# A change to a kernel

A Trainium2 kernel in raw Bass. Each change is traced through the code before it is run; then its result is given, and at the end why.

## The inputs

From the reference program:

~~~python
kernel_name = 'mk_adaln_attn_ffn_d1_seqx_r8_0429c1'
~~~

The reference program's inputs, by name, type and shape:

~~~text
x: float32 [8, 128, 256]
cond_2048: float32 [8, 256]
L0_cond_rms_weight: float32 [256]
L0_cond_Wk: float32 [256, 256]
L0_cond_Wo: float32 [256, 256]
L0_cond_ln_gamma: float32 [256]
L0_cond_ln_beta: float32 [256]
L0_attn_Wq: float32 [256, 2048]
L0_attn_Wk: float32 [256, 2048]
L0_attn_Wv: float32 [256, 2048]
L0_attn_Wo: float32 [2048, 256]
L0_attn_lambda_init: float32 [16]
L0_cond2_W_ih: float32 [256, 768]
L0_cond2_W_hh: float32 [256, 768]
L0_cond2_b_ih: float32 [768]
L0_cond2_b_hh: float32 [768]
L0_ffn_gate_W_packed: int32 [2048, 128]
L0_ffn_gate_scales: float32 [2048, 8]
L0_ffn_up_W_packed: int32 [2048, 128]
L0_ffn_up_scales: float32 [2048, 8]
L0_ffn_down_W_packed: int32 [256, 1024]
L0_ffn_down_scales: float32 [256, 64]
~~~

## The kernel

This version passes the check below. Parts that the changes do not touch are left out, as marked.

~~~python
from contextlib import ExitStack
import numpy as np
import concourse.bass as bass
from concourse import mybir
F32 = mybir.dt.float32
BF16 = mybir.dt.bfloat16
I32 = mybir.dt.int32
ALU = mybir.AluOpType
ACT = mybir.ActivationFunctionType
AX = mybir.AxisListType.X
P = 128
B, T, D = 8, 128, 256
KT = D // P
NBLK = 8
BLK = T // NBLK
H = 16
HD = 128
HHD = HD // 2
SCALE = 1.0 / float(np.sqrt(HHD))
GB = 4
NG = B // GB
UNITS = NG * H
PAIRS = UNITS // 2
W4 = GB * T
MLP = 2048
MT = MLP // P
QB = 32
PK = 3 * P
NQ = 2 * PK // QB
GATES = 3 * D
STEPS = 16
CHUNKS = T // STEPS
HALF = STEPS // 2
TOK = STEPS * B
NJ = 4
MJ = MT // NJ
EPS_RMS = 1e-6
EPS_LN = 1e-6
MASKED = -1e30
GELU_A = 0.044715
GELU_C = 0.7978845608028654
def build(nc, x, cond, rms_weight, Wk_c, Wo_c, ln_gamma, ln_beta, Wq, Wk, Wv, Wo, lambda_init,
          W_ih, W_hh, b_ih, b_hh, gate_W, gate_s, up_W, up_s, down_W, down_s, out):
    ctx = ExitStack()
    with ctx:
        def sb(name, shape, dt=F32):
            return ctx.enter_context(nc.sbuf_tensor(name, shape, dt))
        def sem(name):
            return ctx.enter_context(nc.semaphore(name))
        bank = [ctx.enter_context(nc.psum_tensor(f"bank{i}", [P, 512], F32)) for i in range(8)]
        ident = sb("ident", [P, P])
        ident_h = sb("ident_h", [P, P], BF16)
        mask = sb("mask", [P, GB, T], BF16)
        block_of = sb("block_of", [P, NBLK])
        batch_of = sb("batch_of", [B, B, P])
        ones_row = sb("ones_row", [1, P])
        bias_pick = sb("bias_pick", [2, 3, HALF * B])
        x_sb = sb("x_sb", [P, B, D])
        xn = sb("xn", [P, B, D])
        wk_c = sb("wk_c", [P, KT, D])
# ... lines 61 to 63 left out
        gamma = sb("gamma", [P, KT])
        beta = sb("beta", [P, KT])
        rmsw_b = sb("rmsw_b", [B * NBLK, D])
        query_b = sb("query_b", [B * NBLK, D])
        wquery = sb("wquery", [B * NBLK, D])
        cond_sb = sb("cond_sb", [B, D])
        blocksT = sb("blocksT", [P, KT, B * NBLK])
        junk64 = sb("junk64", [B * NBLK, D])
        junk64a = sb("junk64a", [B * NBLK, D])
# ... lines 73 to 113 left out
        x2T = sb("x2T", [P, KT, T, B])
        packed = sb("packed", [P, 3, P], I32)
        scales = sb("scales", [P, NQ])
# ... lines 117 to 121 left out
        value = sb("value", [P, PK, 2])
        wscaled = sb("wscaled", [P, NQ, QB])
        wguT = sb("wguT", [P, 2 * KT, MLP])
        wdT = sb("wdT", [P, MT, D])
        wih = sb("wih", [P, KT, GATES])
        whh = sb("whh", [P, KT, GATES])
        biases = sb("biases", [2, GATES])
        ring = sb("ring", [P, KT, STEPS, B])
        hchunk = sb("hchunk", [P, KT, TOK])
        rz = sb("rz", [P, 2 * KT, B])
        n_g = sb("n_g", [P, KT, B])
        r_hn = sb("r_hn", [P, KT, B])
        n_pre = sb("n_pre", [P, KT, B])
        zc = sb("zc", [P, KT, B])
        zh = sb("zh", [P, KT, B])
        zn = sb("zn", [P, KT, B])
        g_sq = sb("g_sq", [P, 512])
        g_poly = sb("g_poly", [P, 512])
        g_arg = sb("g_arg", [P, 512])
        g_tanh = sb("g_tanh", [P, 512])
        g_lin = sb("g_lin", [P, 512])
        inter = [sb(f"inter{i}", [P, 512]) for i in range(2)]
        fin = sb("fin", [P, KT, B, STEPS])
        out_sb = sb("out_sb", [P, D])
        x_in = [sem(f"x_in{i}") for i in range(2)]
        wc_in, row_in, gru_in = sem("wc_in"), sem("row_in"), sem("gru_in")
        consts = sem("consts")
        pool_zero = sem("pool_zero")
        wcT_mm, wcT_ev_v, wcT_ev_a = sem("wcT_mm"), sem("wcT_ev_v"), sem("wcT_ev_a")
        blocks_mm, blocks_ev = sem("blocks_mm"), sem("blocks_ev")
        dot_done, h_ready = sem("dot_done"), sem("h_ready")
# ... lines 153 to 170 left out
        value_done, wscaled_done, deq_mm, deq_ev = sem("value_done"), sem("wscaled_done"), sem("deq_mm"), sem("deq_ev")
        y_ev = sem("y_ev")
        step_mm, rz_act, n_act = sem("step_mm"), sem("rz_act"), sem("n_act")
        rhn_done, npre_done, zc_done, zn_done = sem("rhn_done"), sem("npre_done"), sem("zc_done"), sem("zn_done")
        hchunk_done = sem("hchunk_done")
        gate_mm, up_mm, down_mm = sem("gate_mm"), sem("up_mm"), sem("down_mm")
        sq_done, poly_done, arg_done, tanh_done = sem("sq_done"), sem("poly_done"), sem("arg_done"), sem("tanh_done")
        lin_done, inter_done, fin_done = sem("lin_done"), sem("inter_done"), sem("fin_done")
        tr_mm, tr_ev, stored = sem("tr_mm"), sem("tr_ev"), sem("stored")
        def cols(b, n, k):
            return bank[b][:, 0:n * k].rearrange("p (n k) -> p n k", n=n)
        QB_, KB_, VB_, SB_, TO_, YB_ = 0, 1, 2, (3, 4), 5, (6, 7)
        GI_, GATE_, UP_, DOWN_, TR_ = (0, 1), (2, 3), (4, 5), 6, 7
        n_rows = 5
        block = ctx.enter_context(nc.Block())
        def attention(eng, step):
            for g in range(NG):
                first, last = g * H // 2, (g + 1) * H // 2 - 1
                for p in (first,):
                    for par in range(2):
                        step(p, 2 * p + par, par, g)
                with eng.Fori(first + 1, last) as p:
                    for par in range(2):
                        step(p, p * 2 + par, par, g)
                for par in range(2):
                    step(last, 2 * last + par, par, g)
        def chunks(eng, chunk):
            chunk(0, True, False, True)
            with eng.Fori(1, CHUNKS - 1) as c:
                chunk(c, True, True, True)
            chunk(CHUNKS - 1, True, True, False)
            chunk(CHUNKS, False, True, False)
        @block.sync
        def _(sp):
            x_src = x.rearrange("b t d -> t b d")
            for i in range(2):
                sp.dma_start(x_sb[:, i * GB:(i + 1) * GB, :], x_src[:, i * GB:(i + 1) * GB, :]).then_inc(x_in[i], 16)
            def load_wqkv(u, par, h):
                if not (isinstance(u, int) and u < 2):
                    sp.wait_ge(v_mm, u - 1)
                for i, w in enumerate((Wq, Wk, Wv)):
                    src = w.rearrange("(k p) n -> p k n", p=P)
                    sp.dma_start(wqkv[par][:, i, :, :], src[:, :, bass.ds(h * HD, HD)]).then_inc(wqkv_in[par], 16)
            def load_wo(u, par, h):
                if not (isinstance(u, int) and u < 2):
                    sp.wait_ge(wo_mm, u - 1)
                sp.dma_start(wo[par][:, :], Wo[bass.ds(h * HD, HD), :]).then_inc(wo_in[par], 16)
            def load_packed(p):
                if not (isinstance(p, int) and p < 1):
                    sp.wait_ge(wscaled_done, p)
                sp.dma_start(packed[:, 0, :], gate_W[bass.ds(p * P, P), :]).then_inc(packed_in, 16)
                sp.dma_start(packed[:, 1, :], up_W[bass.ds(p * P, P), :]).then_inc(packed_in, 16)
                sp.dma_start(packed[:, 2, :].rearrange("p (k m) -> p k m", k=KT),
                             down_W.rearrange("(k p) m -> p k m", p=P)[:, :, bass.ds(p * (P // 2), P // 2)]).then_inc(packed_in, 16)
                sp.dma_start(scales[:, 0:8], gate_s[bass.ds(p * P, P), :]).then_inc(packed_in, 16)
                sp.dma_start(scales[:, 8:16], up_s[bass.ds(p * P, P), :]).then_inc(packed_in, 16)
                sp.dma_start(scales[:, 16:24].rearrange("p (k m) -> p k m", k=KT),
                             down_s.rearrange("(k p) m -> p k m", p=P)[:, :, bass.ds(p * 4, 4)]).then_inc(packed_in, 16)
            load_wqkv(0, 0, 0)
            load_packed(0)
            sp.dma_start(wih[:, :, :], W_ih.rearrange("(k p) n -> p k n", p=P)).then_inc(gru_in, 16)
            sp.dma_start(whh[:, :, :], W_hh.rearrange("(k p) n -> p k n", p=P)).then_inc(gru_in, 16)
            sp.dma_start(biases[0:1, :], b_ih.rearrange("(a n) -> a n", a=1)).then_inc(gru_in, 16)
            sp.dma_start(biases[1:2, :], b_hh.rearrange("(a n) -> a n", a=1)).then_inc(gru_in, 16)
            def step(p, u, par, g):
                h = u - g * H
                if isinstance(u, int) and h == H - 1:
                    if g < NG - 1:
                        load_wqkv(u + 1, 1 - par, 0)
                else:
                    load_wqkv(u + 1, 1 - par, h + 1)
                load_wo(u, par, h)
                if par == 1 and not (isinstance(p, int) and p == PAIRS - 1):
                    load_packed(p + 1)
            attention(sp, step)
            def store(c, gru, mlp, more):
                if not mlp:
                    return
                sp.wait_ge(tr_ev, c)
                sp.dma_start(out[:, bass.ds((c - 1) * STEPS, STEPS), :],
                             out_sb[:, :]).then_inc(stored, 16)
            chunks(sp, store)
            sp.wait_ge(stored, 16 * CHUNKS)
        @block.gpsimd
        def _(pool):
            pool.memset(ident[:, :], 0.0).then_inc(pool_zero, 1)
            pool.memset(mask[:, :, :], 0.0).then_inc(pool_zero, 1)
            pool.memset(block_of[:, :], 1.0).then_inc(pool_zero, 1)
            pool.memset(batch_of[:, :, :], 0.0).then_inc(pool_zero, 1)
            pool.memset(bias_pick[:, :, :], 1.0).then_inc(pool_zero, 1)
            pool.memset(ones_row[:, :], 1.0).then_inc(consts, 1)
            pool.wait_ge(pool_zero, 5)
            pool.affine_select(out=ident[:, :], in_=ident[:, :], compare_op=ALU.not_equal, fill=1.0, base=0,
                               pattern=[[-1, P]], channel_multiplier=1).then_inc(pool_zero, 1)
            pool.affine_select(out=mask[:, :, :], in_=mask[:, :, :], compare_op=ALU.is_ge, fill=MASKED, base=0,
                               pattern=[[0, GB], [-1, T]], channel_multiplier=1).then_inc(consts, 1)
            pool.affine_select(out=block_of[:, :], in_=block_of[:, :], compare_op=ALU.is_ge, fill=0.0, base=0,
                               pattern=[[-BLK, NBLK]], channel_multiplier=1).then_inc(pool_zero, 1)
            pool.affine_select(out=batch_of[:, :, :], in_=batch_of[:, :, :], compare_op=ALU.not_equal, fill=1.0,
                               base=0, pattern=[[-1, B], [0, P]], channel_multiplier=1).then_inc(consts, 1)
            pool.affine_select(out=bias_pick[:, 1, :], in_=bias_pick[:, 1, :], compare_op=ALU.is_ge, fill=0.0,
                               base=0, pattern=[[0, HALF * B]], channel_multiplier=-1).then_inc(consts, 1)
            pool.affine_select(out=bias_pick[:, 2, :], in_=bias_pick[:, 2, :], compare_op=ALU.is_ge, fill=0.0,
                               base=-1, pattern=[[0, HALF * B]], channel_multiplier=1).then_inc(consts, 1)
            pool.wait_ge(pool_zero, 7)
            pool.tensor_copy(ident_h[:, :], ident[:, :]).then_inc(consts, 1)
            pool.affine_select(out=block_of[:, :], in_=block_of[:, :], compare_op=ALU.is_ge, fill=0.0,
                               base=BLK - 1, pattern=[[BLK, NBLK]], channel_multiplier=-1).then_inc(consts, 1)
        NCONST = 8
        @block.tensor
        def _(pe):
            pe.wait_ge(consts, NCONST - 1)
            pe.wait_ge(wc_in, 32)
            for i, (w, b) in enumerate(((wk_c, 0), (wo_c, 1))):
                dst = cols(b, KT, D)
# ... lines 286 to 293 left out
                for k in range(KT):
                    last = pe.matmul(blk[:, k, b, :], x_sb[:, b, k * P:(k + 1) * P], block_of[:, :],
                                     start=True, stop=True)
            pe.wait_ge(row_in, 16 * n_rows)
            h0 = bank[2][:, 256:256 + KT * B].rearrange("p (k b) -> p k b", k=KT)
            for k in range(KT):
                last = pe.transpose(h0[:, k, :], cond_sb[:, k * P:(k + 1) * P], ident[0:B, 0:B])
            last.then_inc(blocks_mm, 1)
            pe.wait_ge(blocks_ev, 1)
            pe.wait_ge(wcT_ev_v, 1)
# ... lines 304 to 414 left out
            attention(pe, step)
            project_out(UNITS - 1, 1, start=False, stop=True)
            turn_weights(PAIRS - 1)
            pe.wait_ge(gru_in, 80)
            pe.wait_ge(y_ev, NG)
            pe.wait_ge(deq_ev, 2 * PAIRS)
            def gates_in(half, t0):
                gi = bank[GI_[half]][:, :].rearrange("p (g c) -> p g c", g=8)
                for n, (gate, pick) in enumerate([(0, 0), (1, 0), (2, 0), (3, 0), (4, 2), (5, 2), (4, 1), (5, 1)]):
                    own = pick == 2
                    last = pe.matmul(gi[:, n, :], biases[:, gate * P:(gate + 1) * P], bias_pick[:, pick, :],
                                     start=(n == 0), stop=False, skip_group_check=True)
                    if own:
                        continue
                    for k in range(KT):
                        rhs = x2T[:, k, bass.ds(t0, HALF), :]
                        last = pe.matmul(gi[:, n, :], wih[:, k, gate * P:(gate + 1) * P],
                                         rhs, start=False, stop=(k == KT - 1),
                                         skip_group_check=True)
            def recur(s):
                gi = bank[GI_[s // HALF]][:, :].rearrange("p (g t b) -> p g t b", g=8, t=HALF)
                for gate in range(GATES // P):
                    for k in range(KT):
                        last = pe.matmul(gi[:, gate, s % HALF, :], whh[:, k, gate * P:(gate + 1) * P],
                                         ring[:, k, (s - 1) % STEPS, :], start=False, stop=(k == KT - 1),
                                         skip_group_check=True)
                last.then_inc(step_mm, 1)
            def hidden(f, j, up):
                if j == 0 and not up:
                    pe.wait_ge(hchunk_done, f + 1)
                if not up and not (isinstance(f, int) and f == 0 and j < 2):
                    pe.wait_ge(inter_done, f * MJ + max(j - 1, 0))
                dst = bank[(UP_ if up else GATE_)[j % 2]]
                for n in range(NJ):
                    m = NJ * j + n
                    for k in range(KT):
                        last = pe.matmul(dst[:, n * TOK:(n + 1) * TOK], wguT[:, (KT if up else 0) + k, m * P:(m + 1) * P],
                                         hchunk[:, k, :], start=(k == 0), stop=(k == KT - 1))
                last.then_inc(up_mm if up else gate_mm, 1)
# ... lines 454 to 461 left out
                                         inter[j % 2][:, n * TOK:(n + 1) * TOK], start=(m == 0 and o == 0),
                                         stop=(m == MT - 1), skip_group_check=True)
                last.then_inc(down_mm, 1)
            def turn_out(f):
                pe.wait_ge(fin_done, f + 1)
                if not (isinstance(f, int) and f == 0):
                    pe.wait_ge(tr_ev, f)
                for o in range(KT):
                    last = pe.transpose(bank[TR_][:, o * P:(o + 1) * P],
                                        fin[:, o, :, :].rearrange("p b t -> p (b t)"), ident[:, :])
                last.then_inc(tr_mm, 1)
            def chunk(c, gru, mlp, more):
                f = c - 1
                for s in range(STEPS):
                    if gru:
                        pe.wait_ge(h_ready, c * STEPS + (s + 1))
                        recur(s)
                        if s == 2:
                            gates_in(1, c * STEPS + HALF)
                        if s == 12 and more:
                            gates_in(0, c * STEPS + STEPS)
                    if mlp:
                        if s % 3 == 0 and s // 3 < MJ:
                            hidden(f, s // 3, False)
                        if s % 3 == 1 and s // 3 < MJ:
                            hidden(f, s // 3, True)
                        if s >= 5 and (s - 5) % 3 == 0:
                            down(f, (s - 5) // 3)
                if mlp:
                    turn_out(f)
            gates_in(0, 0)
            chunks(pe, chunk)
        @block.scalar
        def _(act):
            act.dma_start(wk_c[:, :, :], Wk_c.rearrange("(k p) n -> p k n", p=P)).then_inc(wc_in, 16)
            act.dma_start(wo_c[:, :, :], Wo_c.rearrange("(k p) n -> p k n", p=P)).then_inc(wc_in, 16)
            act.dma_start(rmsw_b[:, :], rms_weight.rearrange("(a n) -> a n", a=1).broadcast_to([B * NBLK, D])).then_inc(row_in, 16)
            act.dma_start(query_b[:, :], cond[1:2, :].broadcast_to([B * NBLK, D])).then_inc(row_in, 16)
            act.dma_start(cond_sb[:, :], cond).then_inc(row_in, 16)
            act.dma_start(lam[:, :], lambda_init.rearrange("(a n) -> a n", a=1).broadcast_to([P, H])).then_inc(row_in, 16)
            with nc.allow_non_contiguous_dma(reason="two short vectors onto partitions"):
                act.dma_start(gamma[:, :], ln_gamma.rearrange("(k p) -> p k", p=P)).then_inc(row_in, 8 * 2)
                act.dma_start(beta[:, :], ln_beta.rearrange("(k p) -> p k", p=P)).then_inc(gru_in, 16)
            act.wait_ge(row_in, 16 * n_rows)
            act.activation(lam_e[:, :], lam[:, :], ACT.Exp, scale=-1.0).then_inc(lam_exp, 1)
            act.wait_ge(wcT_mm, 2)
            act.activation(woT_c[:, :, :], cols(1, KT, D), ACT.Copy).then_inc(wcT_ev_a, 1)
            act.wait_ge(dot_done, 1)
            act.activation(junk64a[:, :], bank[3][0:B * NBLK, 0:D], ACT.Square, accum_out=ssq[:, :]).then_inc(ssq_done, 1)
# ... lines 511 to 516 left out
            for n in range(2, 4):
                act.activation(xT_flat[:, n * 512:(n + 1) * 512], bank[4 + n][:, :], ACT.Copy).then_inc(xT_ev, 1)
            act.wait_ge(rows_done, 1)
            act.activation(row_e[:, :, :], row_s[:, :, :], ACT.Exp).then_inc(rexp_done, 1)
            act.wait_ge(var_done, 1)
            act.activation(std[:, :], var_e[:, :], ACT.Sqrt).then_inc(std_done, 1)
            act.wait_ge(gru_in, 80)
            for g in range(NG):
                act.wait_ge(hT_mm, g + 1)
                for k in range(KT):
                    act.activation(hT[:, k, g * W4:(g + 1) * W4], bank[NG * k + g][:, :], ACT.Identity,
                                   bias=beta[:, k:k + 1], scale=gamma[:, k:k + 1]).then_inc(hT_ev, 1)
            def keys_values(u, par):
                act.wait_ge(k_mm, u + 1)
# ... lines 531 to 538 left out
            def step(p, u, par, g):
                if par == 0 and not (isinstance(p, int) and p == 0):
                    keep_weights(p - 1)
                if not (isinstance(u, int) and u == 0):
                    act.wait_ge(diff_done, u)
                for i in range(2):
                    act.wait_ge(max_done, 2 * u + (i + 1))
                    for b in range(GB):
                        last = act.activation(exps[:, i, b, :], bank[SB_[i]][:, b * T:(b + 1) * T], ACT.Exp,
                                              bias=neg_max[:, i, b:b + 1], scale=1.0,
                                              accum_out=sums[:, i, b:b + 1])
                last.then_inc(exp_done, 1)
                if not (isinstance(u, int) and u == UNITS - 1):
                    keys_values(u + 1, 1 - par)
                act.wait_ge(t_mm, u + 1)
                act.activation(diffT[:, :], bank[TO_][:, :], ACT.Copy).then_inc(t_ev, 1)
            keys_values(0, 0)
            attention(act, step)
            keep_weights(PAIRS - 1)
            def chunk(c, gru, mlp, more):
                f = c - 1
                for s in range(STEPS):
                    if gru:
                        t = c * STEPS + s
                        gi = bank[GI_[s // HALF]][:, :].rearrange("p (g t b) -> p g t b", g=8, t=HALF)
                        act.wait_ge(step_mm, t + 1)
                        act.activation(rz[:, :, :], gi[:, 0:4, s % HALF, :], ACT.Sigmoid).then_inc(rz_act, 1)
                        act.wait_ge(npre_done, t + 1)
                        act.activation(n_g[:, :, :], n_pre[:, :, :], ACT.Tanh).then_inc(n_act, 1)
                    if mlp:
                        if s % 3 == 1 and s // 3 < MJ:
                            j = s // 3
                            act.wait_ge(gate_mm, f * MJ + (j + 1))
                            if not (isinstance(f, int) and f == 0 and j == 0):
                                act.wait_ge(poly_done, f * MJ + j)
                            act.activation(g_sq[:, :], bank[GATE_[j % 2]][:, :], ACT.Square).then_inc(sq_done, 1)
                        if s % 3 == 0 and 3 <= s < 3 + 3 * MJ:
                            j = s // 3 - 1
                            act.wait_ge(arg_done, f * MJ + (j + 1))
                            if not (isinstance(f, int) and f == 0 and j == 0):
                                act.wait_ge(lin_done, f * MJ + j)
                            act.activation(g_tanh[:, :], g_arg[:, :], ACT.Tanh, scale=GELU_C).then_inc(tanh_done, 1)
                if mlp:
                    act.wait_ge(tr_mm, f + 1)
                    if not (isinstance(f, int) and f == 0):
                        act.wait_ge(stored, 16 * f)
                    act.activation(out_sb[:, :], bank[TR_][:, 0:D], ACT.Copy).then_inc(tr_ev, 1)
            chunks(act, chunk)
        @block.vector
        def _(dve):
            mark = [0]
            def then(ins):
                mark[0] += 1
                ins.then_inc(dve1, 1)
                dve.wait_ge(dve1, mark[0])
            dve.wait_ge(row_in, 16 * n_rows)
            then(dve.tensor_tensor(wquery[:, :], rmsw_b[:, :], query_b[:, :], ALU.mult))
            dve.wait_ge(wcT_mm, 1)
            dve.tensor_copy(wkT_c[:, :, :], cols(0, KT, D)).then_inc(wcT_ev_v, 1)
            dve.wait_ge(blocks_mm, 1)
            dve.tensor_copy(blocksT[:, :, :], cols(2, KT, B * NBLK)).then_inc(blocks_ev, 1)
            dve.tensor_copy(ring[:, :, STEPS - 1, :],
                            bank[2][:, 256:256 + KT * B].rearrange("p (k b) -> p k b", k=KT)).then_inc(h_ready, 1)
            dve.wait_ge(lam_exp, 1)
            then(dve.tensor_scalar(lam_1[:, :], lam_e[:, :], 1.0, None, ALU.add))
            then(dve.reciprocal(lam_r[:, :], lam_1[:, :]))
            dve.tensor_scalar(neg_lam[:, :], lam_r[:, :], -1.0, None, ALU.mult).then_inc(lam_done, 1)
            dve.wait_ge(keys_mm, 1)
            dve.scalar_tensor_tensor(out=junk64[:, :], in0=bank[3][0:B * NBLK, 0:D], scalar=1.0, in1=wquery[:, :],
# ... lines 608 to 646 left out
            def queries(u):
                dve.wait_ge(q_mm, u + 1)
                dve.tensor_scalar(qT[:, :], bank[QB_][:, :], SCALE, None, ALU.mult).then_inc(q_ev, 1)
# ... lines 650 to 665 left out
            def weights(p):
# ... lines 667 to 669 left out
                dve.wait_ge(value_done, p + 1)
                if not (isinstance(p, int) and p == 0):
                    dve.wait_ge(deq_mm, 2 * p)
                dve.tensor_tensor(wscaled[:, :, :], value.rearrange("p (n q) i -> p n (q i)", n=NQ),
                                  scales[:, :].unsqueeze(2).broadcast_to([P, NQ, QB]), ALU.mult).then_inc(wscaled_done, 1)
            def step(p, u, par, g):
                h = u - g * H
                dve.wait_ge(s_mm, u + 1)
                if not (isinstance(u, int) and u == 0):
                    dve.wait_ge(exp_done, u)
                for i in range(2):
                    dve.tensor_reduce(neg_max[:, i, :], cols(SB_[i], GB, T), AX, ALU.max, negate=True).then_inc(max_done, 1)
                if par == 0:
                    codes(p)
                else:
                    weights(p)
                dve.wait_ge(exp_done, u + 1)
                dve.reciprocal(rsums[:, :, :], sums[:, :, :]).then_inc(rsum_done, 1)
                dve.wait_ge(rsum_done, u + 1)
                dve.tensor_scalar(coef2[:, :], rsums[:, 1, :], neg_lam[:, bass.ds(h, 1)], None, ALU.mult).then_inc(coef_done, 1)
                for b in range(GB):
                    last = dve.tensor_scalar(probs1[:, b, :], exps[:, 0, b, :], rsums[:, 0, b:b + 1], None, ALU.mult)
                last.then_inc(coef_done, 1)
                dve.wait_ge(coef_done, 2 * u + 2)
                for b in range(GB):
                    last = dve.scalar_tensor_tensor(out=diff[:, b, :], in0=exps[:, 1, b, :], scalar=coef2[:, b:b + 1],
                                                    in1=probs1[:, b, :], op0=ALU.mult, op1=ALU.add)
                last.then_inc(diff_done, 1)
                if not (isinstance(u, int) and u == UNITS - 1):
                    queries(u + 1)
                if par == 0:
                    magnitudes(p)
                dve.wait_ge(o_mm, u + 1)
                dve.tensor_copy(attT[:, :], bank[TO_][:, :]).then_inc(o_ev, 1)
                if isinstance(u, int) and u == H:
                    residual(0)
            def residual(g):
                dve.wait_ge(wo_mm, (g + 1) * H)
                for k in range(KT):
                    last = dve.tensor_tensor(x2T[:, k, :, g * GB:(g + 1) * GB].rearrange("p t b -> p b t"),
                                             cols(YB_[k], GB, T), xT[:, k, g * GB:(g + 1) * GB, :], ALU.add)
                last.then_inc(y_ev, 1)
            queries(0)
            attention(dve, step)
            residual(1)
            def chunk(c, gru, mlp, more):
                f = c - 1
                if mlp:
                    dve.wait_ge(h_ready, c * STEPS + 1)
                    if not (isinstance(f, int) and f == 0):
                        dve.wait_ge(up_mm, f * MJ)
                    dve.tensor_copy(hchunk[:, :, :], ring.rearrange("p k t b -> p k (t b)")).then_inc(hchunk_done, 1)
                for s in range(STEPS):
                    if gru:
                        t = c * STEPS + s
                        gi = bank[GI_[s // HALF]][:, :].rearrange("p (g t b) -> p g t b", g=8, t=HALF)
                        dve.wait_ge(rz_act, t + 1)
                        dve.tensor_tensor(r_hn[:, :, :], gi[:, 4:6, s % HALF, :], rz[:, 0:KT, :], ALU.mult).then_inc(rhn_done, 1)
                        dve.wait_ge(rhn_done, t + 1)
                        dve.tensor_tensor(n_pre[:, :, :], gi[:, 6:8, s % HALF, :], r_hn[:, :, :], ALU.add).then_inc(npre_done, 1)
                        dve.tensor_scalar(zc[:, :, :], rz[:, KT:, :], -1.0, 1.0, ALU.mult, ALU.add).then_inc(zc_done, 1)
                        dve.tensor_tensor(zh[:, :, :], rz[:, KT:, :], ring[:, :, (s - 1) % STEPS, :], ALU.mult)
                        dve.wait_ge(zc_done, t + 1)
                        dve.wait_ge(n_act, t + 1)
                        dve.tensor_tensor(zn[:, :, :], zc[:, :, :], n_g[:, :, :], ALU.mult).then_inc(zn_done, 1)
                        dve.wait_ge(zn_done, t + 1)
                        dve.tensor_tensor(ring[:, :, s, :], zn[:, :, :], zh[:, :, :], ALU.add).then_inc(h_ready, 1)
                    if mlp:
                        if s % 3 == 2 and s // 3 < MJ:
                            j = s // 3
                            n = f * MJ + (j + 1)
                            dve.wait_ge(sq_done, n)
                            dve.tensor_scalar(g_poly[:, :], g_sq[:, :], GELU_A, 1.0, ALU.mult, ALU.add).then_inc(poly_done, 1)
                            dve.wait_ge(poly_done, n)
                            dve.tensor_tensor(g_arg[:, :], bank[GATE_[j % 2]][:, :], g_poly[:, :], ALU.mult).then_inc(arg_done, 1)
# ... lines 745 to 767 left out
_INS = ['x', 'cond_2048', 'L0_cond_rms_weight', 'L0_cond_Wk', 'L0_cond_Wo', 'L0_cond_ln_gamma', 'L0_cond_ln_beta',
# ... lines 769 to 772 left out
_OUTS = [((8, 128, 256), 'float32')]
def kernel(**inputs):
# ... lines 775 to 780 left out
    for name in _INS:
        a = _np.ascontiguousarray(inputs[name])
        arrays[f"in_{name}_dram"] = a
        args.append(nc.dram_tensor(f"in_{name}_dram", a.shape, _mybir.dt.from_np(a.dtype), kind="ExternalInput").ap())
    for i, (shape, dtype) in enumerate(_OUTS):
        dt = _mybir.dt.from_np(_np.dtype(dtype))
        args.append(nc.dram_tensor(f"out_{i}_dram", shape, dt, kind="ExternalOutput").ap())
# ... lines 788 to 792 left out
~~~

## The check

Each version is built for the chip and then run in the instruction-level simulator with its race detector on. The run must end, and the outputs must be finite and agree with the reference within bounds. A version can fail by a data race, a semaphore race, a deadlock, NaN or inf, wrong values, a read of memory that it has not written, or a refusal by the build. The simulator fills memory that was never written with NaN and refuses most reads of bytes that still belong to an earlier tile. The race detector takes semaphore waits and drains, with what follows from them, as order. Queue order serves between TensorE's matmuls and transposes, except in the row-tile case below; on another engine it does not order a compute instruction's write after an earlier compute instruction's read, whatever the distance. It also counts as data races, when nothing orders them, two engines on one PSUM bank and 32-partition quadrant, reads included; two matmuls from different row tiles of one tiling mode into one bank and quadrant; and two Pool instructions in which different Q7 cores both read or both write the same 16 partitions, the cores being counted from each operand's start partition. A wait on an engine's compute instruction covers its earlier compute instructions. Most reads of SBUF or PSUM bytes last written under another tensor's name are refused, padding included.

## Change 1, to the kernel above

~~~diff
--- before.py
+++ after.py
@@ -30,7 +30,9 @@
 GATES = 3 * D
 STEPS = 16
 CHUNKS = T // STEPS
-HALF = STEPS // 2
+QD = 32
+NQD = P // QD
+FQ = D // NQD
 TOK = STEPS * B
 NJ = 4
 MJ = MT // NJ
@@ -54,7 +56,7 @@
         block_of = sb("block_of", [P, NBLK])
         batch_of = sb("batch_of", [B, B, P])
         ones_row = sb("ones_row", [1, P])
-        bias_pick = sb("bias_pick", [2, 3, HALF * B])
+        pick = sb("pick", [P, P + QD])
         x_sb = sb("x_sb", [P, B, D])
         xn = sb("xn", [P, B, D])
         wk_c = sb("wk_c", [P, KT, D])
@@ -66,7 +68,6 @@
         rmsw_b = sb("rmsw_b", [B * NBLK, D])
         query_b = sb("query_b", [B * NBLK, D])
         wquery = sb("wquery", [B * NBLK, D])
-        cond_sb = sb("cond_sb", [B, D])
         blocksT = sb("blocksT", [P, KT, B * NBLK])
         junk64 = sb("junk64", [B * NBLK, D])
         junk64a = sb("junk64a", [B * NBLK, D])
@@ -125,22 +126,26 @@
         wdT = sb("wdT", [P, MT, D])
         wih = sb("wih", [P, KT, GATES])
         whh = sb("whh", [P, KT, GATES])
-        biases = sb("biases", [2, GATES])
-        ring = sb("ring", [P, KT, STEPS, B])
+        gate_bias = sb("gate_bias", [P, GATES])
+        bias_h = sb("bias_h", [P, 2 * D])
+        x_chunk = sb("x_chunk", [P, KT, TOK])
+        gates = sb("gates", [P, 4, D])
+        gates_next = sb("gates_next", [P, 3, D])
+        h_row = sb("h_row", [P, FQ])
+        ring = sb("ring", [P, STEPS, KT, QD])
         hchunk = sb("hchunk", [P, KT, TOK])
-        rz = sb("rz", [P, 2 * KT, B])
-        n_g = sb("n_g", [P, KT, B])
-        r_hn = sb("r_hn", [P, KT, B])
-        n_pre = sb("n_pre", [P, KT, B])
-        zc = sb("zc", [P, KT, B])
-        zh = sb("zh", [P, KT, B])
-        zn = sb("zn", [P, KT, B])
-        g_sq = sb("g_sq", [P, 512])
-        g_poly = sb("g_poly", [P, 512])
-        g_arg = sb("g_arg", [P, 512])
-        g_tanh = sb("g_tanh", [P, 512])
-        g_lin = sb("g_lin", [P, 512])
-        inter = [sb(f"inter{i}", [P, 512]) for i in range(2)]
+        rz = sb("rz", [P, 2 * FQ])
+        n_g = sb("n_g", [P, FQ])
+        r_hn = sb("r_hn", [P, FQ])
+        n_pre = sb("n_pre", [P, FQ])
+        zc = sb("zc", [P, FQ])
+        zh = sb("zh", [P, FQ])
+        zn = sb("zn", [P, FQ])
+        mlp_a = x_sb.rearrange("p b d -> p (b d)")
+        mlp_b = xn.rearrange("p b d -> p (b d)")
+        g_sq, g_poly, g_arg, g_tanh = (mlp_a[:, i * 512:(i + 1) * 512] for i in range(4))
+        g_lin = mlp_b[:, 0:512]
+        inter = [mlp_b[:, (i + 1) * 512:(i + 2) * 512] for i in range(2)]
         fin = sb("fin", [P, KT, B, STEPS])
         out_sb = sb("out_sb", [P, D])
         x_in = [sem(f"x_in{i}") for i in range(2)]
@@ -172,6 +177,9 @@
         y_ev = sem("y_ev")
         step_mm, rz_act, n_act = sem("step_mm"), sem("rz_act"), sem("n_act")
         rhn_done, npre_done, zc_done, zn_done = sem("rhn_done"), sem("npre_done"), sem("zc_done"), sem("zn_done")
+        hrow_done, h_zero, ab_in = sem("hrow_done"), sem("h_zero"), sem("ab_in")
+        x_chunk_done, gates_mm, gates_ev = sem("x_chunk_done"), sem("gates_mm"), sem("gates_ev")
+        gates_used, gates_moved = sem("gates_used"), sem("gates_moved")
         hchunk_done = sem("hchunk_done")
         gate_mm, up_mm, down_mm = sem("gate_mm"), sem("up_mm"), sem("down_mm")
         sq_done, poly_done, arg_done, tanh_done = sem("sq_done"), sem("poly_done"), sem("arg_done"), sem("tanh_done")
@@ -180,8 +188,8 @@
         def cols(b, n, k):
             return bank[b][:, 0:n * k].rearrange("p (n k) -> p n k", n=n)
         QB_, KB_, VB_, SB_, TO_, YB_ = 0, 1, 2, (3, 4), 5, (6, 7)
-        GI_, GATE_, UP_, DOWN_, TR_ = (0, 1), (2, 3), (4, 5), 6, 7
-        n_rows = 5
+        STEP_, GATE_, UP_, DOWN_, TR_ = (0, 1), (2, 3), (4, 5), 6, 7
+        n_rows = 3
         block = ctx.enter_context(nc.Block())
         def attention(eng, step):
             for g in range(NG):
@@ -196,7 +204,8 @@
                     step(last, 2 * last + par, par, g)
         def chunks(eng, chunk):
             chunk(0, True, False, True)
-            with eng.Fori(1, CHUNKS - 1) as c:
+            chunk(1, True, True, True)
+            with eng.Fori(2, CHUNKS - 1) as c:
                 chunk(c, True, True, True)
             chunk(CHUNKS - 1, True, True, False)
             chunk(CHUNKS, False, True, False)
@@ -229,9 +238,15 @@
             load_wqkv(0, 0, 0)
             load_packed(0)
             sp.dma_start(wih[:, :, :], W_ih.rearrange("(k p) n -> p k n", p=P)).then_inc(gru_in, 16)
-            sp.dma_start(whh[:, :, :], W_hh.rearrange("(k p) n -> p k n", p=P)).then_inc(gru_in, 16)
-            sp.dma_start(biases[0:1, :], b_ih.rearrange("(a n) -> a n", a=1)).then_inc(gru_in, 16)
-            sp.dma_start(biases[1:2, :], b_hh.rearrange("(a n) -> a n", a=1)).then_inc(gru_in, 16)
+            b_ih_row, b_hh_row = (b.rearrange("(a n) -> a n", a=1) for b in (b_ih, b_hh))
+            sp.dma_start(gate_bias[:, :], b_ih_row.broadcast_to([P, GATES])).then_inc(gru_in, 16)
+            sp.dma_start(bias_h[:, :], b_hh_row[:, 0:2 * D].broadcast_to([P, 2 * D])).then_inc(gru_in, 16)
+            sp.dma_start(gates[:, 2, :], b_hh_row[:, 2 * D:GATES].broadcast_to([P, D])).then_inc(gru_in, 16)
+            sp.wait_ge(h_zero, 1)
+            for j in range(NQD):
+                sp.dma_start(whh[j * QD:(j + 1) * QD, :, :],
+                             W_hh[j * FQ:(j + 1) * FQ, :].rearrange("(k i) n -> i k n", i=QD)).then_inc(gru_in, 16)
+                sp.dma_start(h_row[j * QD:j * QD + B, :], cond[:, j * FQ:(j + 1) * FQ]).then_inc(gru_in, 16)
             def step(p, u, par, g):
                 h = u - g * H
                 if isinstance(u, int) and h == H - 1:
@@ -257,7 +272,8 @@
             pool.memset(mask[:, :, :], 0.0).then_inc(pool_zero, 1)
             pool.memset(block_of[:, :], 1.0).then_inc(pool_zero, 1)
             pool.memset(batch_of[:, :, :], 0.0).then_inc(pool_zero, 1)
-            pool.memset(bias_pick[:, :, :], 1.0).then_inc(pool_zero, 1)
+            pool.memset(pick[:, :], 0.0).then_inc(pool_zero, 1)
+            pool.memset(h_row[:, :], 0.0).then_inc(h_zero, 1)
             pool.memset(ones_row[:, :], 1.0).then_inc(consts, 1)
             pool.wait_ge(pool_zero, 5)
             pool.affine_select(out=ident[:, :], in_=ident[:, :], compare_op=ALU.not_equal, fill=1.0, base=0,
@@ -268,18 +284,17 @@
                                pattern=[[-BLK, NBLK]], channel_multiplier=1).then_inc(pool_zero, 1)
             pool.affine_select(out=batch_of[:, :, :], in_=batch_of[:, :, :], compare_op=ALU.not_equal, fill=1.0,
                                base=0, pattern=[[-1, B], [0, P]], channel_multiplier=1).then_inc(consts, 1)
-            pool.affine_select(out=bias_pick[:, 1, :], in_=bias_pick[:, 1, :], compare_op=ALU.is_ge, fill=0.0,
-                               base=0, pattern=[[0, HALF * B]], channel_multiplier=-1).then_inc(consts, 1)
-            pool.affine_select(out=bias_pick[:, 2, :], in_=bias_pick[:, 2, :], compare_op=ALU.is_ge, fill=0.0,
-                               base=-1, pattern=[[0, HALF * B]], channel_multiplier=1).then_inc(consts, 1)
+            pool.affine_select(out=pick[:, :], in_=pick[:, :], compare_op=ALU.not_equal, fill=1.0, base=0,
+                               pattern=[[-1, P + QD]], channel_multiplier=1).then_inc(consts, 1)
             pool.wait_ge(pool_zero, 7)
             pool.tensor_copy(ident_h[:, :], ident[:, :]).then_inc(consts, 1)
             pool.affine_select(out=block_of[:, :], in_=block_of[:, :], compare_op=ALU.is_ge, fill=0.0,
                                base=BLK - 1, pattern=[[BLK, NBLK]], channel_multiplier=-1).then_inc(consts, 1)
-        NCONST = 8
+        NCONST = 6
+        NGRU = 4 + 2 * NQD
         @block.tensor
         def _(pe):
-            pe.wait_ge(consts, NCONST - 1)
+            pe.wait_ge(consts, NCONST)
             pe.wait_ge(wc_in, 32)
             for i, (w, b) in enumerate(((wk_c, 0), (wo_c, 1))):
                 dst = cols(b, KT, D)
@@ -294,10 +309,6 @@
                 for k in range(KT):
                     last = pe.matmul(blk[:, k, b, :], x_sb[:, b, k * P:(k + 1) * P], block_of[:, :],
                                      start=True, stop=True)
-            pe.wait_ge(row_in, 16 * n_rows)
-            h0 = bank[2][:, 256:256 + KT * B].rearrange("p (k b) -> p k b", k=KT)
-            for k in range(KT):
-                last = pe.transpose(h0[:, k, :], cond_sb[:, k * P:(k + 1) * P], ident[0:B, 0:B])
             last.then_inc(blocks_mm, 1)
             pe.wait_ge(blocks_ev, 1)
             pe.wait_ge(wcT_ev_v, 1)
@@ -415,29 +426,35 @@
             attention(pe, step)
             project_out(UNITS - 1, 1, start=False, stop=True)
             turn_weights(PAIRS - 1)
-            pe.wait_ge(gru_in, 80)
+            pe.wait_ge(gru_in, 16 * NGRU)
             pe.wait_ge(y_ev, NG)
             pe.wait_ge(deq_ev, 2 * PAIRS)
-            def gates_in(half, t0):
-                gi = bank[GI_[half]][:, :].rearrange("p (g c) -> p g c", g=8)
-                for n, (gate, pick) in enumerate([(0, 0), (1, 0), (2, 0), (3, 0), (4, 2), (5, 2), (4, 1), (5, 1)]):
-                    own = pick == 2
-                    last = pe.matmul(gi[:, n, :], biases[:, gate * P:(gate + 1) * P], bias_pick[:, pick, :],
-                                     start=(n == 0), stop=False, skip_group_check=True)
-                    if own:
-                        continue
-                    for k in range(KT):
-                        rhs = x2T[:, k, bass.ds(t0, HALF), :]
-                        last = pe.matmul(gi[:, n, :], wih[:, k, gate * P:(gate + 1) * P],
-                                         rhs, start=False, stop=(k == KT - 1),
-                                         skip_group_check=True)
+            def gates_in(c, part):
+                n0, n1 = ((0, 2 * D), (2 * D, GATES))[part]
+                pe.wait_ge(x_chunk_done, c + 1)
+                if part == 1:
+                    pe.wait_ge(gates_ev, 2 * c + 1)
+                elif not (isinstance(c, int) and c <= 2):
+                    pe.wait_ge(tr_ev, c - 2)
+                for k in range(KT):
+                    last = pe.matmul(bank[TR_][:, 0:n1 - n0], x_chunk[:, k, :], wih[:, k, n0:n1],
+                                     start=(k == 0), stop=(k == KT - 1))
+                last.then_inc(gates_mm, 1)
+            def inputs_of(s):
+                for j in range(NQD):
+                    last = pe.matmul(bank[STEP_[s % 2]][j * QD:(j + 1) * QD, 0:4 * FQ], pick[:, s * B:s * B + QD],
+                                     gates[:, :, j * FQ:(j + 1) * FQ], start=True, stop=False,
+                                     skip_group_check=True, tile_position=(0, j * QD))
+                if s == STEPS - 1:
+                    last.then_inc(gates_used, 1)
             def recur(s):
-                gi = bank[GI_[s // HALF]][:, :].rearrange("p (g t b) -> p g t b", g=8, t=HALF)
-                for gate in range(GATES // P):
-                    for k in range(KT):
-                        last = pe.matmul(gi[:, gate, s % HALF, :], whh[:, k, gate * P:(gate + 1) * P],
-                                         ring[:, k, (s - 1) % STEPS, :], start=False, stop=(k == KT - 1),
-                                         skip_group_check=True)
+                for k in range(KT):
+                    for j in range(NQD):
+                        last = pe.matmul(bank[STEP_[s % 2]][j * QD:(j + 1) * QD, 0:3 * FQ],
+                                         ring[:, (s - 1) % STEPS, k, :],
+                                         whh[:, k, :].rearrange("p (g f) -> p g f", g=3)[:, :, j * FQ:(j + 1) * FQ],
+                                         start=False, stop=(k == KT - 1), skip_group_check=True,
+                                         tile_position=(0, j * QD))
                 last.then_inc(step_mm, 1)
             def hidden(f, j, up):
                 if j == 0 and not up:
@@ -462,9 +479,11 @@
                                          inter[j % 2][:, n * TOK:(n + 1) * TOK], start=(m == 0 and o == 0),
                                          stop=(m == MT - 1), skip_group_check=True)
                 last.then_inc(down_mm, 1)
-            def turn_out(f):
+            def turn_out(f, more):
                 pe.wait_ge(fin_done, f + 1)
-                if not (isinstance(f, int) and f == 0):
+                if more:
+                    pe.wait_ge(gates_ev, 2 * f + 6)
+                elif not (isinstance(f, int) and f == 0):
                     pe.wait_ge(tr_ev, f)
                 for o in range(KT):
                     last = pe.transpose(bank[TR_][:, o * P:(o + 1) * P],
@@ -476,10 +495,15 @@
                     if gru:
                         pe.wait_ge(h_ready, c * STEPS + (s + 1))
                         recur(s)
-                        if s == 2:
-                            gates_in(1, c * STEPS + HALF)
-                        if s == 12 and more:
-                            gates_in(0, c * STEPS + STEPS)
+                        if s < STEPS - 1:
+                            inputs_of(s + 1)
+                        elif more:
+                            pe.wait_ge(gates_moved, c + 2)
+                            inputs_of(0)
+                        if s == 2 and more:
+                            gates_in(c + 1, 0)
+                        if s == 9 and more:
+                            gates_in(c + 1, 1)
                     if mlp:
                         if s % 3 == 0 and s // 3 < MJ:
                             hidden(f, s // 3, False)
@@ -488,8 +512,11 @@
                         if s >= 5 and (s - 5) % 3 == 0:
                             down(f, (s - 5) // 3)
                 if mlp:
-                    turn_out(f)
+                    turn_out(f, more)
             gates_in(0, 0)
+            gates_in(0, 1)
+            pe.wait_ge(gates_moved, 1)
+            inputs_of(0)
             chunks(pe, chunk)
         @block.scalar
         def _(act):
@@ -497,11 +524,10 @@
             act.dma_start(wo_c[:, :, :], Wo_c.rearrange("(k p) n -> p k n", p=P)).then_inc(wc_in, 16)
             act.dma_start(rmsw_b[:, :], rms_weight.rearrange("(a n) -> a n", a=1).broadcast_to([B * NBLK, D])).then_inc(row_in, 16)
             act.dma_start(query_b[:, :], cond[1:2, :].broadcast_to([B * NBLK, D])).then_inc(row_in, 16)
-            act.dma_start(cond_sb[:, :], cond).then_inc(row_in, 16)
             act.dma_start(lam[:, :], lambda_init.rearrange("(a n) -> a n", a=1).broadcast_to([P, H])).then_inc(row_in, 16)
             with nc.allow_non_contiguous_dma(reason="two short vectors onto partitions"):
-                act.dma_start(gamma[:, :], ln_gamma.rearrange("(k p) -> p k", p=P)).then_inc(row_in, 8 * 2)
-                act.dma_start(beta[:, :], ln_beta.rearrange("(k p) -> p k", p=P)).then_inc(gru_in, 16)
+                act.dma_start(gamma[:, :], ln_gamma.rearrange("(k p) -> p k", p=P)).then_inc(ab_in, 16)
+                act.dma_start(beta[:, :], ln_beta.rearrange("(k p) -> p k", p=P)).then_inc(ab_in, 16)
             act.wait_ge(row_in, 16 * n_rows)
             act.activation(lam_e[:, :], lam[:, :], ACT.Exp, scale=-1.0).then_inc(lam_exp, 1)
             act.wait_ge(wcT_mm, 2)
@@ -520,7 +546,7 @@
             act.activation(row_e[:, :, :], row_s[:, :, :], ACT.Exp).then_inc(rexp_done, 1)
             act.wait_ge(var_done, 1)
             act.activation(std[:, :], var_e[:, :], ACT.Sqrt).then_inc(std_done, 1)
-            act.wait_ge(gru_in, 80)
+            act.wait_ge(ab_in, 32)
             for g in range(NG):
                 act.wait_ge(hT_mm, g + 1)
                 for k in range(KT):
@@ -555,16 +581,25 @@
             keys_values(0, 0)
             attention(act, step)
             keep_weights(PAIRS - 1)
+            def move_gates(c):
+                act.wait_ge(gates_ev, 2 * c + 2)
+                if not (isinstance(c, int) and c == 0):
+                    act.wait_ge(gates_used, c)
+                act.activation(gates[:, 0:2, :], gates_next[:, 0:2, :], ACT.Copy)
+                act.activation(gates[:, 3, :], gates_next[:, 2, :], ACT.Copy).then_inc(gates_moved, 1)
+            act.wait_ge(gru_in, 16 * NGRU)
+            move_gates(0)
             def chunk(c, gru, mlp, more):
                 f = c - 1
                 for s in range(STEPS):
                     if gru:
                         t = c * STEPS + s
-                        gi = bank[GI_[s // HALF]][:, :].rearrange("p (g t b) -> p g t b", g=8, t=HALF)
                         act.wait_ge(step_mm, t + 1)
-                        act.activation(rz[:, :, :], gi[:, 0:4, s % HALF, :], ACT.Sigmoid).then_inc(rz_act, 1)
+                        act.activation(rz[:, :], bank[STEP_[s % 2]][:, 0:2 * FQ], ACT.Sigmoid).then_inc(rz_act, 1)
                         act.wait_ge(npre_done, t + 1)
-                        act.activation(n_g[:, :, :], n_pre[:, :, :], ACT.Tanh).then_inc(n_act, 1)
+                        act.activation(n_g[:, :], n_pre[:, :], ACT.Tanh).then_inc(n_act, 1)
+                        if s == STEPS - 2 and more:
+                            move_gates(c + 1)
                     if mlp:
                         if s % 3 == 1 and s // 3 < MJ:
                             j = s // 3
@@ -597,8 +632,6 @@
             dve.tensor_copy(wkT_c[:, :, :], cols(0, KT, D)).then_inc(wcT_ev_v, 1)
             dve.wait_ge(blocks_mm, 1)
             dve.tensor_copy(blocksT[:, :, :], cols(2, KT, B * NBLK)).then_inc(blocks_ev, 1)
-            dve.tensor_copy(ring[:, :, STEPS - 1, :],
-                            bank[2][:, 256:256 + KT * B].rearrange("p (k b) -> p k b", k=KT)).then_inc(h_ready, 1)
             dve.wait_ge(lam_exp, 1)
             then(dve.tensor_scalar(lam_1[:, :], lam_e[:, :], 1.0, None, ALU.add))
             then(dve.reciprocal(lam_r[:, :], lam_1[:, :]))
@@ -670,8 +703,16 @@
                 dve.wait_ge(value_done, p + 1)
                 if not (isinstance(p, int) and p == 0):
                     dve.wait_ge(deq_mm, 2 * p)
-                dve.tensor_tensor(wscaled[:, :, :], value.rearrange("p (n q) i -> p n (q i)", n=NQ),
-                                  scales[:, :].unsqueeze(2).broadcast_to([P, NQ, QB]), ALU.mult).then_inc(wscaled_done, 1)
+                blocks = value.rearrange("p (n q) i -> p n (q i)", n=NQ)
+                scale = scales[:, :].unsqueeze(2).broadcast_to([P, NQ, QB])
+                nb = D // QB
+                for a in range(2):
+                    own = slice(a * nb, (a + 1) * nb)
+                    dve.tensor_tensor(wscaled[:, own, :].rearrange("p (k j) q -> p j k q", k=KT),
+                                      blocks[:, own, :].rearrange("p (j k) q -> p j k q", k=KT),
+                                      scale[:, own, :].rearrange("p (j k) q -> p j k q", k=KT), ALU.mult)
+                dve.tensor_tensor(wscaled[:, 2 * nb:, :], blocks[:, 2 * nb:, :], scale[:, 2 * nb:, :],
+                                  ALU.mult).then_inc(wscaled_done, 1)
             def step(p, u, par, g):
                 h = u - g * H
                 dve.wait_ge(s_mm, u + 1)
@@ -712,28 +753,60 @@
             queries(0)
             attention(dve, step)
             residual(1)
+            dve.wait_ge(gru_in, 16 * NGRU)
+            then(dve.tensor_tensor(gate_bias[:, 0:2 * D], gate_bias[:, 0:2 * D], bias_h[:, :], ALU.add))
+            dve.transpose(ring[:, STEPS - 1, :, :].rearrange("p k q -> p (k q)"), h_row[:, :]).then_inc(h_ready, 1)
+            def tokens(c):
+                if not (isinstance(c, int) and c == 0):
+                    dve.wait_ge(gates_mm, 2 * c)
+                dve.tensor_copy(x_chunk.rearrange("p k (t b) -> p k t b", b=B),
+                                x2T[:, :, bass.ds(c * STEPS, STEPS), :]).then_inc(x_chunk_done, 1)
+            def gates_out(c, part):
+                if part == 0 and not (isinstance(c, int) and c == 0):
+                    dve.wait_ge(gates_moved, c)
+                dve.wait_ge(gates_mm, 2 * c + (part + 1))
+                if part == 0:
+                    dve.tensor_tensor(gates_next[:, 0:2, :], cols(TR_, 2, D),
+                                      gate_bias[:, 0:2 * D].rearrange("p (g f) -> p g f", g=2), ALU.add).then_inc(gates_ev, 1)
+                else:
+                    dve.tensor_tensor(gates_next[:, 2, :], bank[TR_][:, 0:D], gate_bias[:, 2 * D:GATES],
+                                      ALU.add).then_inc(gates_ev, 1)
+            dve.wait_ge(y_ev, NG)
+            tokens(0)
+            gates_out(0, 0)
+            gates_out(0, 1)
             def chunk(c, gru, mlp, more):
                 f = c - 1
                 if mlp:
                     dve.wait_ge(h_ready, c * STEPS + 1)
                     if not (isinstance(f, int) and f == 0):
                         dve.wait_ge(up_mm, f * MJ)
-                    dve.tensor_copy(hchunk[:, :, :], ring.rearrange("p k t b -> p k (t b)")).then_inc(hchunk_done, 1)
+                    for k in range(KT):
+                        last = dve.tensor_copy(hchunk[:, k, :].rearrange("p (t b) -> p t b", b=B), ring[:, :, k, 0:B])
+                    last.then_inc(hchunk_done, 1)
+                if more:
+                    tokens(c + 1)
                 for s in range(STEPS):
                     if gru:
                         t = c * STEPS + s
-                        gi = bank[GI_[s // HALF]][:, :].rearrange("p (g t b) -> p g t b", g=8, t=HALF)
+                        step = bank[STEP_[s % 2]]
                         dve.wait_ge(rz_act, t + 1)
-                        dve.tensor_tensor(r_hn[:, :, :], gi[:, 4:6, s % HALF, :], rz[:, 0:KT, :], ALU.mult).then_inc(rhn_done, 1)
+                        dve.tensor_tensor(r_hn[:, :], step[:, 2 * FQ:3 * FQ], rz[:, 0:FQ], ALU.mult).then_inc(rhn_done, 1)
                         dve.wait_ge(rhn_done, t + 1)
-                        dve.tensor_tensor(n_pre[:, :, :], gi[:, 6:8, s % HALF, :], r_hn[:, :, :], ALU.add).then_inc(npre_done, 1)
-                        dve.tensor_scalar(zc[:, :, :], rz[:, KT:, :], -1.0, 1.0, ALU.mult, ALU.add).then_inc(zc_done, 1)
-                        dve.tensor_tensor(zh[:, :, :], rz[:, KT:, :], ring[:, :, (s - 1) % STEPS, :], ALU.mult)
+                        dve.tensor_tensor(n_pre[:, :], step[:, 3 * FQ:4 * FQ], r_hn[:, :], ALU.add).then_inc(npre_done, 1)
+                        dve.tensor_scalar(zc[:, :], rz[:, FQ:], -1.0, 1.0, ALU.mult, ALU.add).then_inc(zc_done, 1)
+                        dve.tensor_tensor(zh[:, :], rz[:, FQ:], h_row[:, :], ALU.mult)
                         dve.wait_ge(zc_done, t + 1)
                         dve.wait_ge(n_act, t + 1)
-                        dve.tensor_tensor(zn[:, :, :], zc[:, :, :], n_g[:, :, :], ALU.mult).then_inc(zn_done, 1)
+                        dve.tensor_tensor(zn[:, :], zc[:, :], n_g[:, :], ALU.mult).then_inc(zn_done, 1)
                         dve.wait_ge(zn_done, t + 1)
-                        dve.tensor_tensor(ring[:, :, s, :], zn[:, :, :], zh[:, :, :], ALU.add).then_inc(h_ready, 1)
+                        dve.tensor_tensor(h_row[:, :], zn[:, :], zh[:, :], ALU.add).then_inc(hrow_done, 1)
+                        dve.wait_ge(hrow_done, t + 1)
+                        dve.transpose(ring[:, s, :, :].rearrange("p k q -> p (k q)"), h_row[:, :]).then_inc(h_ready, 1)
+                        if s == 3 and more:
+                            gates_out(c + 1, 0)
+                        if s == 12 and more:
+                            gates_out(c + 1, 1)
                     if mlp:
                         if s % 3 == 2 and s // 3 < MJ:
                             j = s // 3
~~~

### Trace

1. Hunks in order.
 - Constants: `HALF` goes; `QD=32`, `NQD=4`, `FQ=64` come.
 - Buffers: `bias_pick`, `cond_sb`, `biases` go; `pick`, `gate_bias`, `bias_h`, `x_chunk`, `gates`, `gates_next`, `h_row` come; `ring` becomes [P,16,2,32]; the GELU tiles become views of `x_sb` and `xn`.
 - Semaphores: eight are added. `STEP_` = banks 0,1; `n_rows` = 3.
 - `chunks`: chunk 1 is peeled off.
 - SP: GRU loads are rewritten, with a wait on `h_zero`.
 - Pool: `pick` and `h_row` memsets, one affine_select; `NCONST` = 6.
 - PE: initial h transpose removed; `gates_in` goes to bank 7; `inputs_of` and `recur` use column tiles; `turn_out` has a new wait.
 - ACT: `ab_in`, `move_gates`, new slices.
 - DVE: permuted `wscaled`, `tokens`, `gates_out`, row-form step with `dve.transpose`.

2. Counts at start. `pool_zero`: memsets of ident, mask, block_of, batch_of, pick make 5; ident and block_of selects make 7. `consts`: ones_row, mask, batch_of, pick, ident_h, block_of make 6, and PE waits `NCONST` = 6. `row_in`: rmsw_b, query_b, lam make 48 = 16*3. `ab_in`: gamma and beta make 32, waited before their printed use. `gru_in`: wih, gate_bias, bias_h, gates[:,2], then 4*2, make 12 DMAs, and `NGRU` = 12. Each wait is on a full total.

3. Removed PE block. Its `row_in` wait guarded `cond_sb`, which is gone. `blocks_mm` now rides on the last block matmul, whose completion covers what DVE copies. The rest of that stretch is left out.

4. Space in bytes per partition: removed 768+1024+3072+1024+512+14336 = 20736; added 640+3072+2048+1024+4096+3072+256+4096+2048 = 20352. The total shrinks.

5. Does the row layout agree with the weights? `h_row` partition j*32+b holds feature j*64+f. The Trainium skill's VectorE page says the transpose works on independent 32×32 blocks, so `ring[j*32+i, s, k, b]` is feature j*64+k*32+i. The `whh` load, "(k i) n -> i k n" from row j*64, places row j*64+k*32+i at partition j*32+i, slot k. They match.

6. hchunk inherits this permutation. In `weights`, nb = 8; output block k*4+j takes input block j*2+k, which is feature j*64+k*32. After turning, slot k and partition j*32+i hold that feature, as hchunk does. The scale is permuted by the same input index. Patterns have three free dims. The down part stays natural, so its output order is unchanged. Could fin read hchunk (lines left out)? The printed lines show no such read.

7. Step matmul contents. `pick[:, s*8:s*8+32]` is a shifted identity; s=15 uses columns 120..151 of 160. Output row j*32+b receives token s*8+b of x_chunk, whose order is (t b). Columns 0..255 are r, z, b_hh n, input n; `recur` adds into 0..191 in order r, z, n. The input-n quarter gets no hidden term. `gates[:,2,:]` is loaded once and `move_gates` writes only 0:2 and 3. Rows 8..31 of each quadrant are other tokens or zeros; `h_row` was zeroed first, so they are finite.

8. Accumulation bits. `inputs_of` start=True per j writes exactly one quadrant; the PSUM page says clearing is per bank and quadrant, so the four groups do not disturb one another. `recur` adds to set bits. All four tiles share row position 0, so no row-tile conflict arises.

9. Banks 0 and 1. Step s, chunk c: PE waits `h_ready` c*16+s+1, runs `recur(s)` in bank s%2, then `inputs_of(s+1)` in the other. Is the other still being read? Its readers were step s-1's sigmoid, r_hn and n_pre, all before the transpose that raised `h_ready` to that value. Closed. At s=15 `inputs_of(0)` targets bank 0, read last in step 14; same argument.

10. Bank 7. `gates_in(0,0)` follows `y_ev` 2. Part 1 waits `gates_ev` 2c+1. In chunk 0, `gates_in(1,0)` follows `gates_moved` 1, hence `gates_ev` 2. In chunk 1, `gates_in(2,0)` follows `gates_moved` 2, hence `gates_ev` 4; no turn_out has run yet, so skipping `tr_ev` is sound. `turn_out(0)` waits `gates_ev` 6, which is `gates_out(2,1)`. In chunk 4, `gates_in(5,0)` waits `tr_ev` 3, raised by turn_out(2) of chunk 3. Chunk 7: f=6 waits `tr_ev` 6. Chunk 8: `tr_ev` 7. Closed.

11. Can the engines wait in a cycle? Chunk c: DVE `tokens(c+1)` waits `gates_mm` 2(c+1), reached before the chunk. PE s=2 needs `x_chunk_done` c+2, already issued. DVE s=3 needs PE s=2; PE s=9 needs DVE s=3; DVE s=12 needs PE s=9. ACT after step 14 needs `gates_ev` 2c+4 from DVE s=12 and `gates_used` c+1 from PE's `inputs_of(15)`, issued right after `recur(14)`. PE then waits `gates_moved` c+2 at s=15, after `recur(15)`. ACT's step-14 work needs nothing from PE s=15. No cycle.

12. gates and gates_next reuse. ACT overwrites gates after `gates_used` c, which is the last reader of the previous chunk. DVE overwrites gates_next after `gates_moved` c. x_chunk is overwritten after both matmul parts.

13. DVE same-engine hazards. `zh` reads h_row with no increment; h_row is rewritten after `zn_done`, a later DVE instruction, whose wait covers zh. The transpose reads h_row; the next write follows a wait on the next `rhn_done`. The hchunk copies read ring slot 0, and its overwrite follows `hrow_done`. The transpose input itself follows `hrow_done`. gate_bias is added through `then`.

14. First values. h_row: Pool memset, SP waits `h_zero`, DMAs, DVE waits `gru_in`, transposes into ring[15]. `recur(0)` reads slot -1%16 = 15 after `h_ready` 1.

15. Aliased GELU tiles. x_sb holds 2048 words, xn 2048, needing 4*512 and 3*512. Names stay x_sb and xn, and each piece is written before it is read. Old readers are front-end work preceding attention, ordered by its semaphore chains, though some lines are left out.

16. Weighing. No printed fault was met. The riskiest access is the reuse of bank 7 by gates and output turn, closed by `pe.wait_ge(gates_ev, 2 * f + 6)` with `pe.wait_ge(tr_ev, c - 2)`. Remaining doubt lies in builder treatment of column-tiled fp32 matmuls and left-out lines. The forecast is a pass.

Verdict before the run: it passes the check (chance of passing: 80 in 100).

### Result

The version passed the check.

## Why change 1 passed

A near version deadlocked:

~~~text
DeadlockException: Deadlock detected!
simulate(): machine quiescent with 29 timeline(s) still parked — deadlock:
  core 0 I-2533: parked on SemWait { wait: SyncWait { sync_type: semaphore, id: 107, ant_name: Some("wcT_mm"), wait_mode: sem_ge_imm, wait_value: Some(2), wait_reg: None }, receive_overhead_ns: 8 }
  core 0 I-3348: parked on SemWait { wait: SyncWait { sync_type: semaphore, id: 107, ant_name: Some("wcT_mm"), wait_mode: sem_ge_imm, wait_value: Some(1), wait_reg: None }, receive_overhead_ns: 7 }
[cut]
~~~

From that version to this one (the hunks that bear on the fault; 12 others are left out):

~~~diff
--- before.py
+++ after.py
@@ -290,6 +291,6 @@
             pool.affine_select(out=block_of[:, :], in_=block_of[:, :], compare_op=ALU.is_ge, fill=0.0,
                                base=BLK - 1, pattern=[[BLK, NBLK]], channel_multiplier=-1).then_inc(consts, 1)
-        NCONST = 7
-        NGRU = 5 + 2 * NQD
+        NCONST = 6
+        NGRU = 4 + 2 * NQD
         @block.tensor
         def _(pe):
@@ -434,15 +435,17 @@
                 if part == 1:
                     pe.wait_ge(gates_ev, 2 * c + 1)
-                elif not (isinstance(c, int) and c <= 1):
-                    pe.wait_ge(tr_ev, c - 1)
+                elif not (isinstance(c, int) and c <= 2):
+                    pe.wait_ge(tr_ev, c - 2)
                 for k in range(KT):
                     last = pe.matmul(bank[TR_][:, 0:n1 - n0], x_chunk[:, k, :], wih[:, k, n0:n1],
                                      start=(k == 0), stop=(k == KT - 1))
                 last.then_inc(gates_mm, 1)
-            def inputs_of(s, par):
+            def inputs_of(s):
                 for j in range(NQD):
-                    pe.matmul(bank[STEP_[s % 2]][j * QD:(j + 1) * QD, 0:4 * FQ], pick[:, s * B:s * B + QD],
-                              gates[par][:, :, j * FQ:(j + 1) * FQ], start=True, stop=False,
-                              skip_group_check=True, tile_position=(0, j * QD))
+                    last = pe.matmul(bank[STEP_[s % 2]][j * QD:(j + 1) * QD, 0:4 * FQ], pick[:, s * B:s * B + QD],
+                                     gates[:, :, j * FQ:(j + 1) * FQ], start=True, stop=False,
+                                     skip_group_check=True, tile_position=(0, j * QD))
+                if s == STEPS - 1:
+                    last.then_inc(gates_used, 1)
             def recur(s):
                 for k in range(KT):
~~~

The count most easily broken is `consts`. Six Pool instructions raise it: the `ones_row` memset, the selects on `mask`, `batch_of`, `pick` and `block_of`, and the copy to `ident_h`. PE's first wait is `pe.wait_ge(consts, NCONST)`, and `NCONST = 6` equals that total. The passing kernel before the change had seven increments, two of them on `bias_pick`, and waited for `NCONST - 1` with `NCONST = 8`. The change replaced those two selects by one.

The near version had `NCONST = 7`. No hunk shown alters its Pool increments or its wait, so with the same six increments the wait can never be met. The rule is from the code: a wait above the sum of all increments never ends. PE then issues no matmul and `wcT_mm` stays 0. The message shows that: I-2533 waits for 2, likely ACT's `act.wait_ge(wcT_mm, 2)`; I-3348 waits for 1, likely DVE's `dve.wait_ge(wcT_mm, 1)`. PE's own line is cut from the print.

A second deadlock lay behind it, not run, if the near version called `gates_in(c + 1, 0)` where this one does; that call is not printed for it. `pe.wait_ge(tr_ev, c - 1)` for c = 2 stands in chunk 1 at s = 2 and needs `tr_ev` 1, which follows `turn_out(0)` at that chunk's end on the same PE queue. Now `pe.wait_ge(tr_ev, c - 2)` asks only for the previous chunk's turn.

On a chip. No chip run of this version is shown, and a pass in the simulator leaves that open.

The trace in hindsight. The forecast was right. Step 2 decided it: its list of six `consts` increments against `NCONST` is the count the near version got wrong. Step 10 closed the other one: `gates_in(5,0)` in chunk 4 waits `tr_ev` 3, raised by `turn_out(2)` of chunk 3, an earlier chunk.

Recounted: `gru_in` 4 + 8 = 12 DMAs, 20736 bytes removed against 20352 added, `gates_ev` 6 for `turn_out(0)`, all as written. Steps 3, 6 and 15 rested partly on left-out lines: the front end, the readers of `hchunk` behind `fin`, and the last uses of `x_sb` and `xn`. The result settles those for the simulator, and also step 16's doubt about the builder and column-tiled fp32 matmuls.

To carry over. When a change adds or removes setup instructions that raise a counting semaphore, recount the increments against the constant in the wait. Where a wait moves inside a pipelined loop, check that the same engine's queue does not raise it only later in that trip.
